# A change to a kernel

A Trainium2 kernel in Tile for eight cores. Each change is traced through the code before it is run; then its result is given, and at the end why.

## The inputs

From the reference program:

~~~python
kernel_name = 'mk_prb_d1_jaxref_r8_53a8ca'
_drawn_inputs = setup_float32
def setup_float32(seed: int=0):
    np.random.seed(seed)
    _w = jnp.asarray
    def _L0_attn_setup():
        import math
        import jax, jax.numpy as jnp
        import numpy as np
        B, T, C, H = (1, 512, 128, 16)
        HD = C // H
        def get_slopes(n):
            def pow2(n):
                start = 2 ** (-2 ** (-(math.log2(n) - 3)))
                return [start * start ** i for i in range(n)]
            if math.log2(n).is_integer():
                return pow2(n)
            cp2 = 2 ** math.floor(math.log2(n))
            return pow2(cp2) + get_slopes(2 * cp2)[0::2][:n - cp2]
        key = jax.random.key(0)
        ks = jax.random.split(key, 5)
        x = jax.random.normal(ks[0], (B, T, C), dtype=jnp.float32)
        mk = lambda k: 0.02 * jax.random.normal(k, (C, C), dtype=jnp.float32)
        return {'x': x, 'Wq': mk(ks[1]), 'bq': jnp.zeros((C,), jnp.float32), 'Wk': mk(ks[2]), 'bk': jnp.zeros((C,), jnp.float32), 'Wv': mk(ks[3]), 'bv': jnp.zeros((C,), jnp.float32), 'Wo': 0.02 / math.sqrt(24) * jax.random.normal(ks[4], (C, C), dtype=jnp.float32), 'bo': jnp.zeros((C,), jnp.float32)}
    _L0_attn_in = _L0_attn_setup()
    def _L0_ffn_setup():
        import jax, jax.numpy as jnp
        import numpy as np
        D_MODEL = 128
        HIDDEN = 512
        NUM_EXPERTS = 8
        TOP_K = 2
        DEPTH = 12
        DEPTH_SCALE = 1.0 / np.sqrt(DEPTH)
        key = jax.random.key(0)
        k_x, k_r, k_g, k_u, k_d = jax.random.split(key, 5)
        s_in = 1.0 / np.sqrt(D_MODEL)
        s_hid = 1.0 / np.sqrt(HIDDEN)
        return {'x': jax.random.normal(k_x, (2, 256, D_MODEL), dtype=jnp.float32), 'Wr': jax.random.normal(k_r, (D_MODEL, NUM_EXPERTS), dtype=jnp.float32) * s_in, 'Wg': jax.random.normal(k_g, (NUM_EXPERTS, D_MODEL, HIDDEN), dtype=jnp.float32) * s_in, 'Wu': jax.random.normal(k_u, (NUM_EXPERTS, D_MODEL, HIDDEN), dtype=jnp.float32) * s_in, 'Wd': jax.random.normal(k_d, (NUM_EXPERTS, HIDDEN, D_MODEL), dtype=jnp.float32) * s_hid}
    _L0_ffn_in = _L0_ffn_setup()
    _d = {'L0_attn_x': _L0_attn_in['x'], 'L0_attn_Wq': _L0_attn_in['Wq'], 'L0_attn_bq': _L0_attn_in['bq'], 'L0_attn_Wk': _L0_attn_in['Wk'], 'L0_attn_bk': _L0_attn_in['bk'], 'L0_attn_Wv': _L0_attn_in['Wv'], 'L0_attn_bv': _L0_attn_in['bv'], 'L0_attn_Wo': _L0_attn_in['Wo'], 'L0_attn_bo': _L0_attn_in['bo'], 'L0_ffn_Wr': _L0_ffn_in['Wr'], 'L0_ffn_Wg': _L0_ffn_in['Wg'], 'L0_ffn_Wu': _L0_ffn_in['Wu'], 'L0_ffn_Wd': _L0_ffn_in['Wd']}
    _x0 = _d['L0_attn_x']
    _d['L0_attn_x'] = jax.random.normal(jax.random.fold_in(jax.random.key(0), 1), (4, 1024, 128), dtype=_x0.dtype)
    del _x0
    return _d
def setup_float32(seed=0):
    import zlib
    import numpy as np
    out = dict(_drawn_inputs(seed))
    spreads = {'L0_attn_bq': (0.0, 0.8),
     'L0_attn_bk': (0.0, 0.8),
     'L0_attn_bv': (0.0, 0.8),
     'L0_attn_bo': (0.0, 0.1)}
    factors = {'L0_attn_Wq': 8.0, 'L0_attn_Wk': 8.0, 'L0_attn_Wv': 8.0, 'L0_attn_Wo': 8.0}
    for name, (base, spread) in spreads.items():
        noise = np.random.default_rng([zlib.crc32(name.encode()), seed]).standard_normal(out[name].shape)
        drawn = base * np.exp(spread * noise) if base else spread * noise
        out[name] = jnp.asarray(drawn.astype(out[name].dtype))
    for name, factor in factors.items():
        out[name] = (out[name] * factor).astype(out[name].dtype)
    return out
def setup_inputs():
    return {k: jnp.asarray(v).astype(jnp.bfloat16) for k, v in setup_float32(0).items()}
~~~

## The kernel

This version passes the check below. Lines that stand in the diff are not repeated here, as marked.

~~~python
import math
import ml_dtypes
import numpy as np
import concourse.bass as bass
from concourse import mybir
BF = mybir.dt.bfloat16
F32 = mybir.dt.float32
U32 = mybir.dt.uint32
AF = mybir.ActivationFunctionType
ALU = mybir.AluOpType
AX = mybir.AxisListType
NH = 16
HD = 8
SC = 1.0 / math.sqrt(8.0)
CAP = 192
HC = CAP // 2
NBF = ml_dtypes.bfloat16
def input_shard_spec():
    return {"L0_attn_x": (("core_a", "core_b"), None, None)}
def _f32cols(a):
    a = np.ascontiguousarray(a.astype(np.float32))
    return a.view(np.uint16).view(NBF)
def _consts():
    slopes = np.array([2.0 ** (-0.5 * (i + 1)) for i in range(NH)], np.float64) * math.sqrt(8.0)
    s_hi = slopes.astype(NBF)
    s_mid = (slopes - s_hi.astype(np.float64)).astype(NBF)
    cc = np.zeros((4, 1024 + 512 + 128 + 256), NBF)
    k = np.arange(1024)
    cc[0, 0:1024] = (k // 8) * 8 - 1024
    cc[1, 0:1024] = k % 8 + 1
    cc[2:4, 0:1024] = 1.0
    q = 2 * np.arange(512)
    cc[0, 1024:1536] = (q // 8) * 8 - 1024
    cc[1, 1024:1536] = q % 8 + 1
    cc[2:4, 1024:1536] = 1.0
    for h in range(8):
        cc[0, 1536 + 16 * h + 8 : 1536 + 16 * h + 10] = 1.0
        cc[1, 1536 + 16 * h + 10 : 1536 + 16 * h + 12] = 1.0
        cc[2, 1536 + 16 * h + 12 : 1536 + 16 * h + 14] = 1.0
        for g in range(2):
            o = 1664 + 128 * g + 16 * h
            a, b = s_hi[8 * g + h], s_mid[8 * g + h]
            cc[2, o + 8 : o + 12] = np.array([a, b, a, b])
            cc[0:2, o + 12] = -a
    st = np.zeros((128, 128 + 16 + CAP + 128 + 128), NBF)
    st[:, 0:128] = np.eye(128)
# ... lines 47 to 53 stand in the diff
    st[:, o + 128 : o + 256] = 1.0
    s2 = np.zeros((128, 8 + 8 + 32), np.float32)
    s2[:, 0:8] = np.arange(8)[None, :]
    s2[:, 8:16] = np.arange(8)[None, :] * CAP
    dyn = np.zeros((2, 128, 64 + 4), NBF)
    for hb in range(2):
        p = np.arange(128)[:, None]
        c = np.arange(64)[None, :]
        dyn[hb, :, 0:64] = np.where(p <= 2 * c + hb, 0.0, -30000.0)
        dyn[hb, :, 64:68] = _f32cols(np.tile(np.array([[1.0 - hb, float(hb)]]), (128, 1)))
    return cc, st, s2, dyn
def kernel(tc, ins, outs):
    nc = tc.nc
    x = ins["L0_attn_x"]
    out = outs[0]
    cc_np, st_np, s2_np, dyn_np = _consts()
    cc_d = nc.inline_tensor(cc_np, name="cc_const")
    st_d = nc.inline_tensor(st_np, name="st_const")
    s2_d = nc.inline_tensor(s2_np, name="s2_const")
    dyn_d = nc.inline_tensor(dyn_np, name="dyn_const")
    ydr = tc.dram_tile([8 * CAP, 128], BF, name="ydr")
    with (
        tc.sbuf_pool(name="cst", bufs=1) as cst,
        tc.sbuf_pool(name="wk", bufs=4) as wk,
# ... lines 78 to 115 stand in the diff
        wu = cst.tile([128, 8, 512], BF, name="wu")
# ... lines 117 to 123 stand in the diff
        uv = ins["L0_ffn_Wu"][:, :, :].rearrange("e p f -> p e f")
        dv = ins["L0_ffn_Wd"][:, :, :].rearrange("e (k p) c -> p e k c", p=128)
# ... lines 126 to 221 stand in the diff
        ixf = cst.tile([128, 4, 2], F32, name="ixf")
        oh = cst.tile([128, 4, 2, 8], F32, name="oh")
        sm = cst.tile([128, 4, 8], BF, name="sm")
        base = cst.tile([128, 4, 8], F32, name="base")
        posm = cst.tile([128, 4, 8], F32, name="posm")
        slot = cst.tile([128, 4, 2], F32, name="slot")
        sidx = cst.tile([128, 4, 2], U32, name="sidx")
        ww = cst.tile([128, 4, 2], F32, name="ww")
        xn_own = cst.tile([128, 4, 128], BF, name="xn_own")
        pm = cst.tile([128, 8, 4, CAP], BF, name="pm")
        xg = cst.tile([128, 8, CAP], BF, name="xg")
        yg = cst.tile([128, 4, 2, 128], BF, name="yg")
        ydv = ydr[:].rearrange("(e j p) c -> e p j c", j=2, p=HC)
        def route1():
            lg_ps = ps.tile([128, 4, 8], F32, name="lg_ps", tag="gu", bufs=3)
            for t in range(4):
                nc.tensor.matmul(lg_ps[:, t, :], xq[:, 128 * t : 128 * t + 128], wr[:], start=True, stop=True)
            nc.vector.tensor_copy(lg[:], lg_ps[:])
            for t in range(4):
                nc.vector.max(mx[:, t, :], lg[:, t, :])
            for t in range(4):
                nc.vector.max_index(ix[:, t, :], mx[:, t, :], lg[:, t, :])
            nc.vector.tensor_copy(ixf[:], ix[:, :, 0:2])
            i8b = iota8.rearrange("p (a b e) -> p a b e", a=1, b=1).broadcast_to([128, 4, 2, 8])
            ixb = ixf[:].rearrange("p t (k o) -> p t k o", o=1).broadcast_to([128, 4, 2, 8])
            nc.vector.tensor_tensor(oh[:], i8b, ixb, ALU.is_equal)
            nc.vector.tensor_tensor(sm[:], oh[:, :, 0, :], oh[:, :, 1, :], ALU.add)
            xo_ps = ps.tile([128, 4, 128], BF, name="xo_ps", tag="gu", bufs=3)
            for t in range(4):
                nc.tensor.transpose(xo_ps[:, t, :], xq[:, 128 * t : 128 * t + 128], ident)
            nc.vector.tensor_copy(xn_own[:], xo_ps[:])
        def route2():
            cum = ps.tile([128, 4, 8], F32, name="cum", tag="gu", bufs=3)
            for t in range(4):
                nc.tensor.matmul(cum[:, t, :], tri, sm[:, t, :], start=True, stop=(t == 0))
                for t2 in range(t):
                    nc.tensor.matmul(cum[:, t, :], ones, sm[:, t2, :], start=False, stop=(t2 == t - 1))
            nc.vector.scalar_tensor_tensor(posm[:], sm[:], -1024.0, cum[:], ALU.mult, ALU.add)
            nc.vector.tensor_scalar_add(posm[:], posm[:], 1024.0)
            ecb = ecap.rearrange("p (a e) -> p a e", a=1).broadcast_to([128, 4, 8])
            nc.vector.tensor_tensor(base[:], cum[:], ecb, ALU.add)
        def route3():
            bb = base[:].rearrange("p t (k e) -> p t k e", k=1).broadcast_to([128, 4, 2, 8])
            nc.vector.tensor_tensor(oh[:], oh[:], bb, ALU.mult)
            nc.vector.tensor_reduce(slot[:], oh[:], AX.X, ALU.add)
            nc.vector.tensor_scalar_min(slot[:], slot[:], float(8 * CAP - 1))
            nc.vector.tensor_copy(sidx[:], slot[:])
            dl = cst.tile([128, 4], F32, name="dl")
            nc.vector.tensor_tensor(dl[:], mx[:, :, 1], mx[:, :, 0], ALU.subtract)
            ex = cst.tile([128, 4], F32, name="ex")
            nc.scalar.activation(ex[:], dl[:], AF.Exp)
            dn = cst.tile([128, 4], F32, name="dn")
            nc.vector.tensor_scalar_add(dn[:], ex[:], 1.0)
            nc.vector.reciprocal(dn[:], dn[:])
            nc.vector.tensor_scalar_mul(ww[:, :, 0], dn[:], float(0.5 / math.sqrt(12.0)))
            nc.vector.tensor_tensor(ww[:, :, 1], ww[:, :, 0], ex[:], ALU.mult)
        def gather(e):
# ... lines 279 to 285 stand in the diff
            nc.vector.tensor_copy(xg[:, e : e + 2, :], gp[:])
        hs = {}
        def chunk(e, m):
            gu = ps.tile([128, 2, CAP], F32, name="gu", tag="gu", bufs=3)
            nc.tensor.matmul(gu[:, 0, :], wg[:, e, 128 * m : 128 * m + 128], xg[:, e, :], start=True, stop=True)
            nc.tensor.matmul(gu[:, 1, :], wu[:, e, 128 * m : 128 * m + 128], xg[:, e, :], start=True, stop=True)
            th = wk.tile([128, CAP], BF, name="th", tag="th", bufs=3)
            nc.scalar.activation(th[:], gu[:, 0, :], AF.Tanh, scale=0.5)
            sg = wk.tile([128, CAP], BF, name="sg", tag="sg", bufs=3)
            nc.vector.scalar_tensor_tensor(sg[:], th[:], 1.0, gu[:, 0, :], ALU.add, ALU.mult)
            hh = wk.tile([128, CAP], BF, name="hh", tag="hh", bufs=10)
            nc.vector.tensor_tensor(hh[:], sg[:], gu[:, 1, :], ALU.mult)
            hs[(e, m)] = hh
        def down(e):
            yp = ps.tile([HC, 2, 128], F32, name="yp", tag="gu", bufs=3)
            for j in range(2):
                for m in range(4):
                    nc.tensor.matmul(yp[:, j, :], hs[(e, m)][:, HC * j : HC * j + HC], wd[:, e, m, :], start=(m == 0), stop=(m == 3))
            ys = wk.tile([HC, 2, 128], BF, name="ys", tag="ys", bufs=3)
            nc.vector.tensor_copy(ys[:], yp[:])
            nc.sync.dma_start(out=ydv[e], in_=ys[:])
        mo = [None] * 4
        def combine(t):
            for k in range(2):
                nc.gpsimd.indirect_dma_start(out=yg[:, t, k, :], out_offset=None, in_=ydr[:, :], in_offset=bass.IndirectOffsetOnAxis(ap=sidx[:, t, k : k + 1], axis=0))
            a = cst.tile([128, 128], F32, name=f"mo{t}")
# ... lines 312 to 318 stand in the diff
                if m == 1 and e > 0:
                    moe.append(lambda e=e: down(e - 1))
# ... lines 321 to 328 stand in the diff
        evs = [cst.tile([128, 8, 128], BF, name=f"every{t}") for t in range(4)]
        fins = [cst.tile([128, 128], BF, name=f"fin{t}") for t in range(4)]
        ov = out.rearrange("b (t p two) c -> t p b (two c)", two=2, p=128)
        def send(t):
            with tc.collective(replica_groups=[list(range(8))], shared_outs=[evs[t][:]], sems=1) as c:
                (recv,) = c.sems
# ... lines 335 to 384 stand in the diff
                if t in fs and mo[t] is not None and t not in done:
                    done.append(t)
# ... lines 387 to 402 stand in the diff
~~~

## The check

Each version is built for the chip and then run in the instruction-level simulator with its race detector on. The run must end, and the outputs must be finite and agree with the reference within bounds. A version can fail by a data race, a semaphore race, a deadlock, NaN or inf, wrong values, a read of memory that it has not written, or a refusal by the build. The simulator fills memory that was never written with NaN and refuses most reads of bytes that still belong to an earlier tile. Tile gives a tile its slot at its first write; tiles of one tag take their slots in the order in which the code first writes them, while other ready work may be reordered; a deadlock over slots is found when the kernel is built.

## Change 1, to the kernel above

~~~diff
--- before.py
+++ after.py
@@ -47,7 +47,7 @@
     hm = np.zeros((128, 8))
     for h in range(8):
         hm[16 * h : 16 * h + 16, h] = 1.0
-    st[:, 128:144] = _f32cols(hm)
+    st[:, 128:136] = hm
     st[:, 144 : 144 + CAP] = np.arange(CAP)[None, :]
     o = 144 + CAP
     st[:, o : o + 128] = (np.arange(128)[:, None] < np.arange(128)[None, :]).astype(np.float32)
@@ -78,38 +78,49 @@
         tc.psum_pool(name="ps", bufs=1) as ps,
     ):
         nc.scalar.preload_act_table_set("natural_log_exp_and_others")
-        x_sb = cst.tile([128, 8, 128], BF, name="x_sb")
-        xv = x[0].rearrange("(p i) c -> p i c", i=8)
-        nc.sync.dma_start(out=x_sb[:, 0:4, :], in_=xv[:, 0:4, :])
-        nc.scalar.dma_start(out=x_sb[:, 4:8, :], in_=xv[:, 4:8, :])
+        x_sb = cst.tile([128, 2, 4, 128], BF, name="x_sb")
+        xv = x[0].rearrange("(a p i) c -> p a i c", a=2, i=4)
+        nc.sync.dma_start(out=x_sb[:, 0], in_=xv[:, 0])
+        nc.scalar.dma_start(out=x_sb[:, 1], in_=xv[:, 1])
+        wk_p = cst.tile([128, 2, 8, 16], BF, name="wk_p")
+        wq_p = cst.tile([128, 2, 2, 8, 16], BF, name="wq_p")
+        bpad = cst.tile([1, 2, 2, 8, 16], BF, name="bpad")
+        epsb = cst.tile([128, 1], F32, name="epsb")
+        va = [cst.tile([128, 4, 16, 10], BF, name=f"va{a}") for a in range(2)]
+        ph = [cst.tile([128, 16, 128], BF, name=f"ph{k}") for k in range(2)]
+        nc.vector.memset(epsb[:], 1e-5)
+        nc.vector.memset(bpad[:], 0.0)
+        nc.vector.memset(wk_p[:], 0.0)
+        nc.vector.memset(wq_p[:], 0.0)
+        for a in range(2):
+            nc.gpsimd.memset(va[a][:, :, :, 8:9], 1.0)
+        for k in range(2):
+            nc.vector.memset(ph[k][:, :, 0:64], 0.0)
         st = cst.tile([128, st_np.shape[1]], BF, name="st")
+        wqkv = cst.tile([128, 3, 128], BF, name="wqkv")
+        nc.scalar.dma_start(out=wqkv[:, 1, :], in_=ins["L0_attn_Wk"][:, :])
         nc.sync.dma_start(out=st[:], in_=st_d[:, :])
+        nc.scalar.dma_start(out=wqkv[:, 0, :], in_=ins["L0_attn_Wq"][:, :])
+        cc = cst.tile([4, cc_np.shape[1]], BF, name="cc")
+        nc.sync.dma_start(out=cc[:], in_=cc_d[:, :])
         ident = st[:, 0:128]
-        hm = st[:, 128:144].bitcast(F32)
+        hm = st[:, 128:136]
         iota = st[:, 144 : 144 + CAP]
         tri = st[:, 144 + CAP : 272 + CAP]
         ones = st[:, 272 + CAP : 400 + CAP]
+        one_row = st[0:1, 272 + CAP : 273 + CAP]
         pid = nc.gpsimd.partition_id()
         dyn = cst.tile([128, 68], BF, name="dyn")
         nc.gpsimd.dma_start(out=dyn[:], in_=dyn_d[bass.ds(pid % 2, 1), :, :].rearrange("o p f -> p (o f)"))
         cmask = dyn[:, 0:64]
         sel = dyn[:, 64:68].bitcast(F32)
-        xq_res = cst.tile([128, 4, 128], BF, name="xq_res")
-        x2 = x[0].rearrange("(t p two) c -> two p t c", two=2, p=128)
-        wqkv = cst.tile([128, 3, 128], BF, name="wqkv")
-        nc.scalar.dma_start(out=wqkv[:, 1, :], in_=ins["L0_attn_Wk"][:, :])
-        nc.scalar.dma_start(out=wqkv[:, 0, :], in_=ins["L0_attn_Wq"][:, :])
-        cc = cst.tile([4, cc_np.shape[1]], BF, name="cc")
-        nc.sync.dma_start(out=cc[:], in_=cc_d[:, :])
-        bpad = cst.tile([1, 2, 2, 8, 16], BF, name="bpad")
-        nc.gpsimd.memset(bpad[:], 0.0)
         for n, k in enumerate(("bq", "bk")):
             nc.sync.dma_start(out=bpad[:, n, :, :, 0:8], in_=ins["L0_attn_" + k][:].rearrange("(o g h d) -> o g h d", o=1, g=2, h=8), allow_slow_non_contiguous=True)
         nc.scalar.dma_start(out=wqkv[:, 2, :], in_=ins["L0_attn_Wv"][:, :])
         wr = cst.tile([128, 8], BF, name="wr")
-        nc.scalar.dma_start(out=wr[:], in_=ins["L0_ffn_Wr"][:, :])
+        nc.sync.dma_start(out=wr[:], in_=ins["L0_ffn_Wr"][:, :])
         s2 = cst.tile([128, s2_np.shape[1]], F32, name="s2")
-        nc.scalar.dma_start(out=s2[:], in_=s2_d[:, :])
+        nc.sync.dma_start(out=s2[:], in_=s2_d[:, :])
         iota8 = s2[:, 0:8]
         ecap = s2[:, 8:16]
         wg = cst.tile([128, 8, 512], BF, name="wg")
@@ -117,7 +128,8 @@
         wd = cst.tile([128, 8, 4, 128], BF, name="wd")
         bvr = cst.tile([1, 128], BF, name="bvr")
         nc.sync.dma_start(out=bvr[:], in_=ins["L0_attn_bv"][:].rearrange("(o c) -> o c", o=1))
-        nc.gpsimd.dma_start(out=xq_res[:], in_=x2[bass.ds(pid % 2, 1)].rearrange("o p t c -> (o p) t c"))
+        xq_res = cst.tile([128, 4, 128], BF, name="xq_res")
+        x2 = x[0].rearrange("(t p two) c -> two p t c", two=2, p=128)
         wo = cst.tile([128, 128], BF, name="wo")
         bo = cst.tile([128, 128], BF, name="bo")
         gv = ins["L0_ffn_Wg"][:, :, :].rearrange("e p f -> p e f")
@@ -126,96 +138,96 @@
         for e in range(0, 8, 2):
             nc.sync.dma_start(out=wg[:, e : e + 2, :], in_=gv[:, e : e + 2, :])
             nc.sync.dma_start(out=wu[:, e : e + 2, :], in_=uv[:, e : e + 2, :])
+            if e == 0:
+                nc.sync.dma_start(out=wo[:], in_=ins["L0_attn_Wo"][:, :])
             for ee in (e, e + 1):
                 nc.sync.dma_start(out=wd[:, ee], in_=dv[:, ee])
             if e == 0:
-                nc.sync.dma_start(out=wo[:], in_=ins["L0_attn_Wo"][:, :])
                 nc.sync.dma_start(out=bo[:], in_=ins["L0_attn_bo"][:].rearrange("(o c) -> o c", o=1).broadcast_to([128, 128]))
-        wk_p = cst.tile([128, 2, 8, 16], BF, name="wk_p")
-        wq_p = cst.tile([128, 2, 2, 8, 16], BF, name="wq_p")
-        nc.gpsimd.memset(wk_p[:], 0.0)
-        nc.gpsimd.memset(wq_p[:], 0.0)
-        epsb = cst.tile([128, 1], F32, name="epsb")
-        nc.gpsimd.memset(epsb[:], 1e-5)
-        va = cst.tile([128, 8, 16, 10], BF, name="va")
         nc.gpsimd.tensor_copy(wk_p[:, :, :, 0:8], wqkv[:, 1, :].rearrange("p (g h d) -> p g h d", g=2, h=8))
         for par in range(2):
             nc.gpsimd.tensor_scalar_mul(wq_p[:, par, :, :, 0:8], wqkv[:, 0, :].rearrange("p (g h d) -> p g h d", g=2, h=8), sel[:, par : par + 1])
-        nc.gpsimd.memset(va[:], 1.0)
-        ccf = cc[:]
-        kps = []
-        for g in range(2):
-            kp = ps.tile([128, 1024], F32, name="kp", tag="s", bufs=2)
+        nc.gpsimd.dma_start(out=xq_res[:], in_=x2[bass.ds(pid % 2, 1)].rearrange("o p t c -> (o p) t c"))
+        stats = cst.tile([128, 8, 6], F32, name="stats")
+        mv = [cst.tile([128, 4, 2], F32, name=f"mv{a}") for a in range(2)]
+        rstd = [cst.tile([128, 4], F32, name=f"rstd{a}") for a in range(2)]
+        lnv = [cst.tile([128, 4], F32, name=f"lnv{a}") for a in range(2)]
+        xn = cst.tile([128, 8, 128], BF, name="xn")
+        xT = [cst.tile([128, 512], BF, name=f"xT{a}") for a in range(2)]
+        kT = [cst.tile([128, 2, 512], BF, name=f"kT{a}") for a in range(2)]
+        qs = [cst.tile([128, 2, 256], BF, name=f"qs{a}") for a in range(2)]
+        qpad = [[cst.tile([128, 8, 128], BF, name=f"qpad{g}_{t}") for t in range(4)] for g in range(2)]
+        xq = cst.tile([128, 512], BF, name="xq")
+        xq0 = cst.tile([128, 512], BF, name="xq0")
+        kps, qps = [], []
+        def consts(a):
+            kp = ps.tile([128, 2, 512], F32, name="kp", tag="s", bufs=2)
             kps.append(kp)
-            for hf in range(2):
-                sl = slice(512 * hf, 512 * hf + 512)
-                nc.tensor.matmul(kp[:, sl], ccf[0:3, 1536:1664], ccf[0:3, sl], start=True, stop=False)
-                nc.tensor.matmul(kp[:, sl], bpad[:, 1, g].rearrange("o h d -> o (h d)"), ccf[0:1, 0:512] if False else st[0:1, 272 + CAP : 273 + CAP].broadcast_to([1, 512]), start=False, stop=False)
-        qps = []
-        for g in range(2):
-            qp = ps.tile([128, 512], F32, name="qp", tag="gu", bufs=3)
+            qp = ps.tile([128, 2, 256], F32, name="qp", tag="gu", bufs=3)
             qps.append(qp)
-            nc.tensor.matmul(qp[:], ccf[0:3, 1664 + 128 * g : 1792 + 128 * g], ccf[0:3, 1024:1536], start=True, stop=False)
-            nc.tensor.matmul(qp[:], bpad[:, 0, g].rearrange("o h d -> o (h d)"), st[0:1, 272 + CAP : 273 + CAP].broadcast_to([1, 512]), start=False, stop=False)
-        stats = cst.tile([128, 8, 6], F32, name="stats")
-        mean = cst.tile([128, 8], F32, name="mean")
-        md = cst.tile([128, 8], F32, name="md")
-        var = cst.tile([128, 8], F32, name="var")
-        rstd = cst.tile([128, 8], F32, name="rstd")
-        lnv = cst.tile([128, 8], F32, name="lnv")
-        xn = cst.tile([128, 8, 128], BF, name="xn")
-        xT_ps = ps.tile([128, 8, 128], BF, name="xT_ps", tag="o")
-        xT = cst.tile([128, 1024], BF, name="xT")
-        xTi = xT[:].rearrange("c (p i) -> c i p", i=8)
-        for i in range(8):
-            nc.vector.bn_stats(stats[:, i, :], x_sb[:, i, :])
-        nc.vector.tensor_tensor(mean[:], stats[:, :, 1], stats[:, :, 4], ALU.add)
-        nc.vector.tensor_tensor(md[:], stats[:, :, 1], stats[:, :, 4], ALU.subtract)
-        nc.vector.tensor_tensor(var[:], stats[:, :, 2], stats[:, :, 5], ALU.add)
-        nc.vector.tensor_tensor(md[:], md[:], md[:], ALU.mult)
-        nc.vector.scalar_tensor_tensor(var[:], md[:], 32.0, var[:], ALU.mult, ALU.add)
-        nc.scalar.activation(lnv[:], var[:], AF.Ln, bias=epsb[:], scale=1.0 / 128.0)
-        nc.scalar.activation(rstd[:], lnv[:], AF.Exp, scale=-0.5)
-        nc.scalar.preload_act_table_set("exp_and_others")
-        nc.vector.tensor_scalar_mul(mean[:], mean[:], 0.5)
-        for i in range(8):
-            nc.vector.tensor_scalar(xn[:, i, :], x_sb[:, i, :], mean[:, i : i + 1], rstd[:, i : i + 1], ALU.subtract, ALU.mult)
-            nc.tensor.transpose(xT_ps[:, i, :], xn[:, i, :], ident)
-        nc.scalar.copy(xTi[:, 0:4, :], xT_ps[:, 0:4, :])
-        nc.vector.tensor_copy(xTi[:, 4:8, :], xT_ps[:, 4:8, :])
-        ev = xT[:].rearrange("p (j two) -> p two j", two=2)
-        kT = cst.tile([128, 2, 1024], BF, name="kT")
-        qs = cst.tile([128, 2, 512], BF, name="qs")
-        qpad = [cst.tile([128, 8, 512], BF, name=f"qpad{g}") for g in range(2)]
-        for g in range(2):
-            for hf in range(2):
-                sl = slice(512 * hf, 512 * hf + 512)
-                nc.tensor.matmul(kps[g][:, sl], wk_p[:, g].rearrange("p h d -> p (h d)"), xT[:, sl], start=False, stop=True)
-            for par in range(2):
-                nc.tensor.matmul(qps[g][:], wq_p[:, par, g].rearrange("p h d -> p (h d)"), ev[:, par, :], start=False, stop=(par == 1))
-            nc.scalar.copy(kT[:, g, :], kps[g][:])
-            nc.vector.tensor_copy(qs[:, g, :], qps[g][:])
-            for h in range(8):
-                nc.vector.tensor_scalar_mul(qpad[g][:, h, :], qs[:, g, :], hm[:, h : h + 1])
-        for half in range(2):
+            for g in range(2):
+                nc.tensor.matmul(kp[:, g, :], cc[0:3, 1536:1664], cc[0:3, 512 * a : 512 * a + 512], start=True, stop=False, skip_group_check=True)
+                nc.tensor.matmul(kp[:, g, :], bpad[:, 1, g].rearrange("o h d -> o (h d)"), one_row.broadcast_to([1, 512]), start=False, stop=False, skip_group_check=True)
+            for g in range(2):
+                nc.tensor.matmul(qp[:, g, :], cc[0:3, 1664 + 128 * g : 1792 + 128 * g], cc[0:3, 1024 + 256 * a : 1280 + 256 * a], start=(g == 0), stop=False, skip_group_check=True)
+                nc.tensor.matmul(qp[:, g, :], bpad[:, 0, g].rearrange("o h d -> o (h d)"), one_row.broadcast_to([1, 256]), start=False, stop=False, skip_group_check=True)
+        last_exp = [None]
+        def norm(a):
+            for i in range(4):
+                nc.vector.bn_stats(stats[:, 4 * a + i, :], x_sb[:, a, i, :])
+            for i in range(4):
+                nc.vector.bn_aggr(mv[a][:, i, :], stats[:, 4 * a + i, :])
+            nc.scalar.activation(lnv[a][:], mv[a][:, :, 1], AF.Ln, bias=epsb[:])
+            last_exp[0] = nc.scalar.activation(rstd[a][:], lnv[a][:], AF.Exp, scale=-0.5)
+        def project(a):
+            xT_ps = ps.tile([128, 4, 128], BF, name="xT_ps", tag="o" if a == 0 else "gu", bufs=1 if a == 0 else 3)
+            for i in range(4):
+                nc.vector.tensor_scalar(xn[:, 4 * a + i, :], x_sb[:, a, i, :], mv[a][:, i, 0:1], rstd[a][:, i : i + 1], ALU.subtract, ALU.mult)
+                nc.tensor.transpose(xT_ps[:, i, :], xn[:, 4 * a + i, :], ident)
+            nc.vector.tensor_copy(xT[a][:].rearrange("c (p i) -> c i p", i=4), xT_ps[:])
+            ev = xT[a][:].rearrange("p (j two) -> p two j", two=2)
+            for g in range(2):
+                nc.tensor.matmul(kps[a][:, g, :], wk_p[:, g].rearrange("p h d -> p (h d)"), xT[a][:], start=False, stop=True, skip_group_check=True)
+                for par in range(2):
+                    nc.tensor.matmul(qps[a][:, g, :], wq_p[:, par, g].rearrange("p h d -> p (h d)"), ev[:, par, :], start=False, stop=(par == 1), skip_group_check=True)
+                nc.scalar.copy(kT[a][:, g, :], kps[a][:, g, :])
+                nc.vector.tensor_copy(qs[a][:, g, :], qps[a][:, g, :])
             vp = ps.tile([128, 4, 128], F32, name="vp", tag="gu", bufs=3)
             for i in range(4):
-                nc.tensor.matmul(vp[:, i, :], xT[:, 128 * (4 * half + i) : 128 * (4 * half + i) + 128], wqkv[:, 2, :], start=True, stop=True)
-            nc.scalar.copy(va[:, 4 * half : 4 * half + 4, :, 0:8], vp[:].rearrange("p i (h d) -> p i h d", d=8))
-        xq = cst.tile([128, 512], BF, name="xq")
-        xq0 = cst.tile([128, 512], BF, name="xq0")
-        nc.vector.tensor_scalar_mul(xq0[:], ev[:, 0, :], sel[:, 0:1])
-        nc.vector.scalar_tensor_tensor(xq[:], ev[:, 1, :], sel[:, 1:2], xq0[:], ALU.mult, ALU.add)
-        bvc_ps = ps.tile([128, 1], F32, name="bvc_ps", tag="gu", bufs=3)
+                nc.tensor.matmul(vp[:, i, :], xT[a][:, 128 * i : 128 * i + 128], wqkv[:, 2, :], start=True, stop=True)
+            nc.scalar.copy(va[a][:, :, :, 0:8], vp[:].rearrange("p i (h d) -> p i h d", d=8))
+        def pad(eng, g, t):
+            q = qs[t // 2][:, g, 128 * (t % 2) : 128 * (t % 2) + 128]
+            eng.tensor_tensor(qpad[g][t][:], q.rearrange("p (o q) -> p o q", o=1).broadcast_to([128, 8, 128]), hm.rearrange("p (h o) -> p h o", o=1).broadcast_to([128, 8, 128]), ALU.mult)
+        norm(0)
+        norm(1)
+        with tc.issue_after(last_exp[0].ins):
+            nc.scalar.preload_act_table_set("exp_and_others")
+        consts(0)
+        project(0)
+        for g in range(2):
+            pad(nc.vector, g, 0)
+        for g in range(2):
+            pad(nc.gpsimd, g, 1)
+        consts(1)
+        project(1)
+        for t in (3, 2):
+            for g in range(2):
+                pad(nc.gpsimd, g, t)
+        def own():
+            for a in range(2):
+                ev = xT[a][:].rearrange("p (j two) -> p two j", two=2)
+                sl = slice(256 * a, 256 * a + 256)
+                nc.vector.tensor_scalar_mul(xq0[:, sl], ev[:, 0, :], sel[:, 0:1])
+                nc.vector.scalar_tensor_tensor(xq[:, sl], ev[:, 1, :], sel[:, 1:2], xq0[:, sl], ALU.mult, ALU.add)
         bvc = cst.tile([128, 1], F32, name="bvc")
-        nc.tensor.matmul(bvc_ps[:], bvr[:], st[0:1, 272 + CAP : 273 + CAP], start=True, stop=True)
-        nc.vector.tensor_copy(bvc[:], bvc_ps[:])
         resid = cst.tile([128, 4, 128], F32, name="resid")
-        for t in range(4):
-            nc.gpsimd.tensor_tensor(resid[:, t, :], xq_res[:, t, :], bo[:], ALU.add)
-        ph = [cst.tile([128, 16, 128], BF, name=f"ph{k}") for k in range(2)]
-        for k in range(2):
-            nc.gpsimd.memset(ph[k][:], 0.0)
+        def misc():
+            bvc_ps = ps.tile([128, 1], F32, name="bvc_ps", tag="gu", bufs=3)
+            nc.tensor.matmul(bvc_ps[:], bvr[:], one_row, start=True, stop=True)
+            nc.vector.tensor_copy(bvc[:], bvc_ps[:])
+            for t in range(4):
+                nc.gpsimd.tensor_tensor(resid[:, t, :], xq_res[:, t, :], bo[:], ALU.add)
         lg = cst.tile([128, 4, 8], F32, name="lg")
         mx = cst.tile([128, 4, 8], F32, name="mx")
         ix = cst.tile([128, 4, 8], U32, name="ix")
@@ -279,7 +291,7 @@
             gp = ps.tile([128, 2, CAP], F32, name="gp", tag="gu", bufs=3)
             for ee in range(2):
                 for t in range(4):
-                    nc.vector.tensor_scalar(pm[:, e + ee, t, :], iota, posm[:, t, e + ee : e + ee + 1], None, ALU.is_equal)
+                    (nc.vector if e == 0 else nc.gpsimd).tensor_scalar(pm[:, e + ee, t, :], iota, posm[:, t, e + ee : e + ee + 1], None, ALU.is_equal)
             for ee in range(2):
                 for t in range(4):
                     nc.tensor.matmul(gp[:, ee, :], xn_own[:, t, :], pm[:, e + ee, t, :], start=(t == 0), stop=(t == 3))
@@ -312,7 +324,7 @@
             nc.vector.scalar_tensor_tensor(a[:], yg[:, t, 0, :], ww[:, t, 0:1], resid[:, t, :], ALU.mult, ALU.add)
             nc.vector.scalar_tensor_tensor(a[:], yg[:, t, 1, :], ww[:, t, 1:2], a[:], ALU.mult, ALU.add)
             mo[t] = a
-        moe = [route1, route2, lambda: gather(0), route3]
+        moe = [own, route1, misc, route2, lambda: gather(0), route3]
         for e in range(8):
             for m in range(4):
                 moe.append(lambda e=e, m=m: chunk(e, m))
@@ -321,8 +333,7 @@
                 if m == 2 and e % 2 == 1 and e < 7:
                     moe.append(lambda e=e: gather(e + 1))
         moe.append(lambda: down(7))
-        order = [1, 3, 2, 0]
-        order = [1, 0, 3, 2]
+        order = [0, 1, 3, 2]
         for t in order:
             moe.append(lambda t=t: combine(t))
         fs = {}
@@ -335,50 +346,64 @@
                 c.remote_dma_broadcast_einops(evs[t][:], fins[t][:], remote_sem=recv, repeat="R p f -> S p R f")
                 c.wait_inc(recv, 16, acquire=[evs[t][:]])
             nc.sync.dma_start(out=ov[t], in_=evs[t][:].rearrange("p (b two) c -> p b (two c)", two=2))
-        def units():
-            for t in order:
-                o = ps.tile([128, 16, 9], F32, name="o", tag="o")
-                first = [True]
-                def pv(pt, h, i):
-                    nc.tensor.matmul(o[:, h, :], pt, va[:, i, h, 0:9], start=first[0], stop=True, skip_group_check=True)
-                    first[0] = False
-                ul = [("h", 2 * t + 1, None)] + [("d", 2 * t, g) for g in range(2)] + [("f", i, g) for i in range(2 * t) for g in range(2)]
-                for n, (kind, i, g) in enumerate(ul):
-                    s = ps.tile([128, 1024], F32, name="s", tag="s", bufs=2)
-                    if kind == "h":
-                        for gg in range(2):
-                            nc.tensor.matmul(s[:, 512 * gg : 512 * gg + 512], kT[:, gg, 128 * i : 128 * i + 128], qpad[gg][:, :, 128 * t + 64 : 128 * t + 128], start=True, stop=False)
-                            nc.tensor.matmul(s[:, 512 * gg : 512 * gg + 512], ident, cmask.rearrange("p (o c) -> p o c", o=1).broadcast_to([128, 8, 64]), start=False, stop=True)
-                        p = ph[t % 2]
-                        nc.scalar.activation(p[:, :, 64:128], s[:].rearrange("p (h q) -> p h q", h=16), AF.Exp, scale=SC)
-                        for h in range(16):
-                            pv(p[:, h, :], h, i)
-                    else:
-                        for hh in range(2):
-                            if kind == "d":
-                                nc.tensor.matmul(s[:].rearrange("p (h q) -> p h q", h=8)[:, 4 * hh : 4 * hh + 4, 0:64], ident, cmask.rearrange("p (o c) -> p o c", o=1).broadcast_to([128, 4, 64]), start=True, stop=False, skip_group_check=True)
-                            nc.tensor.matmul(s[:, 512 * hh : 512 * hh + 512], kT[:, g, 128 * i : 128 * i + 128], qpad[g][:, 4 * hh : 4 * hh + 4, 128 * t : 128 * t + 128], start=(kind == "f"), stop=True, skip_group_check=True)
-                        p = wk.tile([128, 8, 128], BF, name="p", tag="p", bufs=6)
-                        nc.scalar.activation(p[:], s[:].rearrange("p (h q) -> p h q", h=8), AF.Exp, scale=SC)
-                        for h in range(8):
-                            pv(p[:, h, :], 8 * g + h, i)
-                    yield
-                rec = wk.tile([128, 16, 1], F32, name="rec", tag="rec", bufs=2)
-                nc.vector.reciprocal(rec[:], o[:, :, 8:9])
-                on = wk.tile([128, 16, 8], BF, name="on", tag="on", bufs=2)
-                nc.vector.tensor_tensor(on[:], o[:, :, 0:8], rec[:].broadcast_to([128, 16, 8]), ALU.mult)
-                oT_ps = ps.tile([128, 128], BF, name="oT_ps", tag="gu", bufs=3)
-                nc.tensor.transpose(oT_ps[:], on[:].rearrange("p h d -> p (h d)"), ident)
-                oT = wk.tile([128, 128], BF, name="oT", tag="oT", bufs=2)
-                nc.vector.tensor_scalar_add(oT[:], oT_ps[:], bvc[:])
-                f_ps = ps.tile([128, 128], F32, name="f_ps", tag="gu", bufs=3)
-                nc.tensor.matmul(f_ps[:], oT[:], wo[:], start=True, stop=True)
-                if mo[t] is None:
-                    fs[t] = cst.tile([128, 128], F32, name=f"fs{t}")
-                    nc.vector.tensor_copy(fs[t][:], f_ps[:])
-                else:
-                    nc.vector.tensor_tensor(fins[t][:], f_ps[:], mo[t][:], ALU.add)
-                    send(t)
+        ul = []
+        for t in order:
+            us = [("d", 2 * t, g) for g in range(2)] + [("h", 2 * t + 1, None)] + [("f", i, g) for i in range(2 * t) for g in range(2)]
+            for n, u in enumerate(us):
+                ul.append((t, n == 0, n == len(us) - 1) + u)
+        cm = cmask.rearrange("p (o c) -> p o c", o=1)
+        st_s, st_p, st_o = {}, {}, {}
+        def emit_s(n):
+            t, first, last, kind, i, g = ul[n]
+            s = ps.tile([128, 1024], F32, name="s", tag="s", bufs=2)
+            st_s[n] = s
+            kc = slice(128 * (i % 4), 128 * (i % 4) + 128)
+            if kind == "h":
+                for gg in range(2):
+                    nc.tensor.matmul(s[:, 512 * gg : 512 * gg + 512], kT[i // 4][:, gg, kc], qpad[gg][t][:, :, 64:128], start=True, stop=False)
+                    nc.tensor.matmul(s[:, 512 * gg : 512 * gg + 512], ident, cm.broadcast_to([128, 8, 64]), start=False, stop=True)
+            else:
+                for hh in range(2):
+                    if kind == "d":
+                        nc.tensor.matmul(s[:].rearrange("p (h q) -> p h q", h=8)[:, 4 * hh : 4 * hh + 4, 0:64], ident, cm.broadcast_to([128, 4, 64]), start=True, stop=False, skip_group_check=True)
+                    nc.tensor.matmul(s[:, 512 * hh : 512 * hh + 512], kT[i // 4][:, g, kc], qpad[g][t][:, 4 * hh : 4 * hh + 4, :], start=(kind == "f"), stop=True, skip_group_check=True)
+        def emit_exp(n):
+            t, first, last, kind, i, g = ul[n]
+            s = st_s.pop(n)
+            if kind == "h":
+                p = ph[t % 2]
+                nc.scalar.activation(p[:, :, 64:128], s[:].rearrange("p (h q) -> p h q", h=16), AF.Exp, scale=SC)
+            else:
+                p = wk.tile([128, 8, 128], BF, name="p", tag="p", bufs=6)
+                nc.scalar.activation(p[:], s[:].rearrange("p (h q) -> p h q", h=8), AF.Exp, scale=SC)
+            st_p[n] = p
+        def emit_pv(n):
+            t, first, last, kind, i, g = ul[n]
+            if first:
+                st_o[t] = ps.tile([128, 16, 9], F32, name="o", tag="o")
+            o = st_o[t]
+            p = st_p.pop(n)
+            for h in range(16 if kind == "h" else 8):
+                hd = h if kind == "h" else 8 * g + h
+                nc.tensor.matmul(o[:, hd, :], p[:, h, :], va[i // 4][:, i % 4, hd, 0:9], start=(first and h == 0), stop=True, skip_group_check=True)
+        def finish(t):
+            o = st_o.pop(t)
+            rec = wk.tile([128, 16, 1], F32, name="rec", tag="rec", bufs=2)
+            nc.vector.reciprocal(rec[:], o[:, :, 8:9])
+            on = wk.tile([128, 16, 8], BF, name="on", tag="on", bufs=2)
+            nc.vector.tensor_tensor(on[:], o[:, :, 0:8], rec[:].broadcast_to([128, 16, 8]), ALU.mult)
+            oT_ps = ps.tile([128, 128], BF, name="oT_ps", tag="gu", bufs=3)
+            nc.tensor.transpose(oT_ps[:], on[:].rearrange("p h d -> p (h d)"), ident)
+            oT = wk.tile([128, 128], BF, name="oT", tag="oT", bufs=2)
+            nc.vector.tensor_scalar_add(oT[:], oT_ps[:], bvc[:])
+            f_ps = ps.tile([128, 128], F32, name="f_ps", tag="gu", bufs=3)
+            nc.tensor.matmul(f_ps[:], oT[:], wo[:], start=True, stop=True)
+            if mo[t] is None:
+                fs[t] = cst.tile([128, 128], F32, name=f"fs{t}")
+                nc.vector.tensor_copy(fs[t][:], f_ps[:])
+            else:
+                nc.vector.tensor_tensor(fins[t][:], f_ps[:], mo[t][:], ALU.add)
+                send(t)
         done = []
         def flush():
             for t in order:
@@ -387,16 +412,19 @@
                     nc.vector.tensor_tensor(fins[t][:], fs[t][:], mo[t][:], ALU.add)
                     send(t)
         mi = 0
-        un = 0
-        for _ in units():
-            un += 1
-            want = max(0, int((un) * len(moe) / 28.0 + 0.999))
+        n_units = len(ul)
+        emit_s(0)
+        emit_s(1)
+        for n in range(n_units):
+            emit_exp(n)
+            if n + 2 < n_units:
+                emit_s(n + 2)
+            want = int((n - 1) * len(moe) / 24.0)
             while mi < min(want, len(moe)):
                 moe[mi]()
                 mi += 1
                 flush()
-        while mi < len(moe):
-            moe[mi]()
-            mi += 1
-            flush()
-        flush()
+            emit_pv(n)
+            if ul[n][2]:
+                finish(ul[n][0])
+                flush()
~~~

### Trace

**Step 1, the hunks in order.**
- `_consts`: `hm` is stored as bf16 in columns 128:136 of `st` instead of f32 pairs in 128:144.
- Loads: `x_sb` becomes `[128,2,4,128]` split over two halves of T. `wk_p`, `wq_p`, `bpad`, `epsb`, `va`, `ph` and their memsets move up, with `one_row` added. `wr` and `s2` move to the sync queue.
- `xq_res`: its tile and its load move later. `wo` is loaded earlier.
- Prologue: split into `consts(a)`, `norm(a)`, `project(a)` and `pad`, using tags `s`, `gu` and `o`. The tiles `xT`, `kT`, `qs`, `qpad` and `va` are now split. The work on `xq`, `bvc` and `resid` moves into the functions `own` and `misc`.
- `gather`: the `pm` masks for `e > 0` go to GpSimd.
- `moe` gains `own` and `misc`; `order` becomes `[0, 1, 3, 2]`.
- Attention: the generator becomes `emit_s`, `emit_exp`, `emit_pv` and `finish`, with scores two units ahead. The rule that paces `moe` changes.

**Step 2, `hm`.** `st[:, 128:136] = hm` fills 8 bf16 columns with 0 or 1, both exact in bf16. The reader `hm = st[:, 128:136]` has no bitcast, so writer and reader agree. Columns 136:144 stay zero from `np.zeros`, and no printed line reads them.

**Step 3, token order.** Does the new split keep the columns of `xT` in token order? `x[0].rearrange("(a p i) c -> p a i c", a=2, i=4)` puts token 512a + 4p + i at `[p, a, i]`. The transpose of slice i has column p, and `xT[a][:].rearrange("c (p i) -> c i p", i=4)` puts it at column 4p + i. For a=1, p=127, i=3 this is column 511, token 1023. Order is kept. `kT[i // 4]` with `kc = 128 * (i % 4)` and `va[i // 4][:, i % 4, ...]` name the same 128 tokens.

**Step 4, memsets and partial writes.** `va` gets 1.0 in column 8 and its columns 0:8 from `vp`; the read is `0:9`, so the tenth column is never read. `ph` gets zeros in `0:64` and the exponentials in `64:128`, which covers the whole tile. `bpad` is zeroed before the bias DMAs write `0:8`, and Tile orders overlapping writes. `wq_p` and `wk_p` are zeroed whole before `0:8` is written.

**Step 5, PSUM accumulation in `consts`.** `kp` is `[128,2,512]` F32, so each g has a 2 KiB bank of its own and `start=True` per g is safe. `qp` is `[128,2,256]` F32, one bank for both g. Does g=1 lose its start? `start=(g == 0)` clears the bits of the whole bank on all four quadrants. The PSUM page of the Trainium skill says a matmul without that flag overwrites where the bit is clear, so the first g=1 matmul overwrites columns 256:512, and later ones accumulate. No second start comes before `qs` is read. That is the idiom of one start for groups at disjoint columns.

**Step 6, PSUM slots.** `s` takes 2 × 2 banks, `gu` 3, `o` 1: 8 in all. The first writes on `gu` in the prologue are qp0, vp0, qp1, xT_ps1, vp1. xT_ps1 needs a free slot, such as qp0's, freed by the two `qs[0]` copies, which depend on nothing after project(0). vp1 needs another, such as vp0's, freed by a scalar copy. On `s`, kp0 and kp1 are followed by score tiles 0 and 1; kp0 and kp1 are freed by the `kT` copies. On `o`, xT_ps0 is freed by its copy to `xT[0]`. No cycle appears.

**Step 7, engines.** `pad(nc.gpsimd, ...)` and the GpSimd `pm` masks read `qs`, `hm`, `iota` and `posm`, all SBUF. No GpSimd operand is in PSUM.

**Step 8, the pipeline of units.** For t the list has 3 + 4t entries: 3, 7, 15, 11 in the order 0, 1, 3, 2, so 36. Score tile n+2 follows `emit_exp(n)`, which frees its slot of two. `emit_pv` of the next t first writes its `o` after `finish` of the former t in the code, so one slot suffices. `emit_s(35)` is the last, at n=33.

**Step 9, who writes `bvc` before `finish` reads it?** The old code wrote `bvc` before the first unit. Now the only writer is `nc.vector.tensor_copy(bvc[:], bvc_ps[:])` inside `misc`. The reader is `nc.vector.tensor_scalar_add(oT[:], oT_ps[:], bvc[:])` in `finish`. `misc` is index 2 of `moe = [own, route1, misc, route2, ...]`.

The length of `moe` is 6 first entries, 32 chunks, 7 `down` for e = 1..7, 3 gathers for e = 1, 3, 5, one `down(7)` and 4 combines: 53. The pacing is `want = int((n - 1) * len(moe) / 24.0)`:
- n=0: int(-2.208) = -2, nothing runs.
- n=1: 0, nothing runs.
- n=2: int(53/24) = int(2.208) = 2, so `own` (index 0) and `route1` (index 1) run, and `mi` is 2.

For t=0 the list is `("d",0,0)`, `("d",0,1)`, `("h",1,None)`, with no `f` entry since `range(0)` is empty. The flag `n == len(us) - 1` is therefore true at global n=2. After `emit_pv(2)` the line `if ul[n][2]: finish(ul[n][0])` calls `finish(0)`.

At that point `misc` has not been called; it comes at n=3, where want = int(4.417) = 4. So `finish(0)` reads `bvc` in program order before any instruction writes it. Tile derives order from the traced order, so the later copy is a write after this read and cannot supply it.

**Step 10, could another line supply it?** `bvc = cst.tile([128, 1], F32, name="bvc")` only declares the tile; no memset names it. `flush()` at n=2 acts only for t with `mo[t]` set, and none is set. The read stays without a writer on every schedule.

**Step 11, remaining places.** `resid` is also written in `misc`, but its reader `combine` is at index 49 or later, so it is safe. `xq` is written by `own`, index 0, before `route1`. `xq_res` is loaded before `misc`. For t=1 the finish comes at n=9, after `misc`.

**Step 12, forecast.** The fault met first is the read of `bvc` in `finish(0)`, certain since it follows from host-side Python arithmetic. It should be reported as a read of memory never written, the tile having no writer and, with the slot given at first write, no slot yet. A NaN through `oT` is the less likely form of the same fault, and a refusal at build is another.

Verdict before the run: it reads memory that it has not written, or goes out of bounds (chance of passing: 3 in 100).

### Result

The version read memory that it had not written, or went out of bounds.

~~~text
concourse.bass_interp.WorkerFailure: Worker process crashed during simulation: 1 (exit code 1), 2 (exit code 1), 3 (exit code 1), 4 (exit code 1), 5 (exit code 1), 6 (exit code 1), 7 (exit code 1), 8 (exit code 1)
Worker 1 raised RuntimeError: Attempt to read data for sbuf tensor bvc_299 (id: 52) accessed memory that's uninitialized
(The other workers' errors are in this exception's `raised`, and on stderr.)
~~~

## Trying a fix

Step 9 found this fault: the uninitialized tensor `bvc_299` in the message is the tile `bvc` that `finish(0)` reads. A repair must trace the write of `bvc` before `finish(0)`; moving `misc` up does that. Swapping it with `route1` puts it inside the two entries run at n=2 and leaves the pacing alone.

~~~diff
--- before.py
+++ after.py
@@ -325,5 +325,5 @@
             nc.vector.scalar_tensor_tensor(a[:], yg[:, t, 1, :], ww[:, t, 1:2], a[:], ALU.mult, ALU.add)
             mo[t] = a
-        moe = [own, route1, misc, route2, lambda: gather(0), route3]
+        moe = [own, misc, route1, route2, lambda: gather(0), route3]
         for e in range(8):
             for m in range(4):
~~~

At n=2, `want` is 2, so `own` and `misc` run before `emit_pv(2)` and `finish(0)`. The length of `moe` stays 53, and `route1` still precedes `route2`. The slot order on `gu` changes: `bvc_ps` now comes before the tiles of `finish(0)` and `lg_ps`, but its only reader needs nothing from them, so no cycle arises. The remaining risk is a second fault in the rewritten prologue that the crash hid. Chance of passing: 88 in 100.

The patched version passed the check.

The run confirms that tracing `misc` before `finish(0)` is enough; the patched version was not run on a chip. The patch cures the fault and keeps all of the change; it gives up only the call of `route1` at n = 2, which moves to n = 3. The order still rests on the pacing: with fewer than 48 entries in `moe`, `want` at n = 2 would be at most 1. A call of `misc()` before the loop would remove that dependence.

## Why change 1 failed

Tile takes dependencies from the order in which the code traces accesses, so a write traced after a read is kept behind it and cannot supply it. The rule is Tile's; the order comes from the pacing. Before the change, the `bvc` copy stood in straight-line code ahead of every attention unit. A chip would also be harmed: the first block would add whatever bytes lay in that slot in place of the bias `bv` (not run).

The trace in hindsight. The forecast was right, by the right cause. Step 9 decided it, and its counts hold. So do step 8's 36 units, step 11's index 49 for `combine` and step 6's 8 PSUM banks.

Step 12 is false in "the tile having no writer": `misc` writes it at n = 3, as step 9 says; the write is only too late. Its "no slot yet" is a guess that the message does not settle. The result settles step 12's open alternatives: the build did not refuse, and the read was caught as uninitialized, not as NaN. The patched version passed, so no second fault lay behind this one under the check.

To carry over. When setup code becomes an entry in a paced work list, compute the pacing for the first trips and check that each tile it writes is traced before its first reader, especially when the first block is the shortest.
